# Gated cross-attention block followed by a routed two-choice expert feed-forward layer

A Trainium2 kernel in raw Bass, and a series of changes to it. Each change is traced through the code, then its result is given.

The kernel takes 4,096 rows in 32 tiles and runs one software-pipelined schedule, `SLOTS`, in which SP, Pool, ACT, PE and DVE each issue their own part of every slot. The attention half splits each tile into two units of eight heads and produces `x1`, the normalised rows in `xn2_dram`, the router logits, and per-expert row lists in `list_dram`. From slot `FFN` on, `ffn(j)` processes 71 list tiles: Pool gathers rows into `xg` (the first five from slot `FFN - 2`), PE multiplies by the weights of the expert that the tile belongs to, ACT and DVE split and square the intermediates, and Pool scatters the scaled results into `y_dram`. SP then loads the two results of each row and the `x1` rows, DVE adds them, and SP stores the output. Semaphores order the engines and the DMAs against each other, over rotating buffers such as `xg` (6), `y_sb` (4), `ys` and `x1s` (6 each).

## The inputs

The reference program's inputs, by name, type and shape:

~~~text
x: float32 [4, 1024, 256]
ctx_1024: float32 [4, 77, 256]
g_xattn: float32 [1]
g_ffn: float32 [1]
L0_xattn_Wq: float32 [256, 256]
L0_xattn_Wk: float32 [256, 256]
L0_xattn_Wv: float32 [256, 256]
L0_xattn_Wo: float32 [256, 256]
L0_xattn_bq: float32 [256]
L0_xattn_bk: float32 [256]
L0_xattn_bv: float32 [256]
L0_xattn_bo: float32 [256]
L0_ffn_Wg: float32 [256, 8]
L0_ffn_W1: float32 [8, 256, 512]
L0_ffn_W2: float32 [8, 512, 256]
~~~

## The kernel

This version passes the check below. Parts that the changes do not touch are left out, as marked.

~~~python
from contextlib import ExitStack
import numpy as np
import concourse.bass as bass
from concourse import mybir
F32 = mybir.dt.float32
F32R = mybir.dt.float32r
BF16 = mybir.dt.bfloat16
I32 = mybir.dt.int32
ALU = mybir.AluOpType
ACT = mybir.ActivationFunctionType
AX = mybir.AxisListType
P = 128
B, S, D = 4, 1024, 256
KEYS = 77
HEADS, DH = 16, 16
E, H = 8, 512
EPS = 1e-5
LOW = -3e38
N = B * S
NT = N // P
DC = D // P
HC = H // P
UNITS = 2 * NT
UH = HEADS // 2
UC = UH * KEYS
QH = UH // 2
QC = QH * KEYS
KC = -(-UC // P)
UPAD = KC * P
WIN = 3
VW = DH + 1
HEAD0 = [min(P * i // KEYS, UH - WIN) for i in range(KC)]
GT = 2
NG = NT // GT
GPB = NG // B
CHOICES = 2
NJ = (CHOICES * N + E * (P - 1)) // P
TPE = N // P
SIZES = [4] * 7 + [2, 1, 1]
GROUPS = [(sum(SIZES[:i]), n) for i, n in enumerate(SIZES)]
RMAX = max(SIZES)
NB = E * TPE
BC = NB // P
YB = 6
YS = 4
FULL_AT = 16
STARTS = [0, CHOICES * FULL_AT - E, NJ]
JW = max(STARTS[1], STARTS[2] - STARTS[1])
TABLE = [47, 75]
TABLE_READ = [53, 80]
TABLE_USE = [56, 82]
FFN = UNITS
XBUF = 5
XG = 6
RL = 4
HW = 512
def constants():
# ... lines 58 to 61 left out
    parts = {
# ... lines 63 to 72 left out
        "block_w": np.concatenate([(p + c * P) // TPE * DC * H for c in range(BC)], 1),
        "fill": np.concatenate([CHOICES * N + row, 0 * row], 0).T.reshape(1, 2 * P) + 0 * p,
    }
    at, cols = {}, 0
# ... lines 77 to 79 left out
    return np.concatenate([a.astype(np.float32) for a in parts.values()], 1), at
def build(nc, x, ctx_in, g_xattn, g_ffn, wq, wk, wv, wo, bq, bk, bv, bo, wg, w1, w2, consts, out):
    _, at = constants()
    xn2_dram = nc.dram_tensor("xn2_scratch", (N, D), F32).ap()
    list_dram = nc.dram_tensor("list_scratch", (E * N, 2), F32).ap()
    x1_dram = nc.dram_tensor("x1_scratch", (N, D), F32).ap()
    y_dram = nc.dram_tensor("y_scratch", ((CHOICES * TPE + 2) * P, D), F32).ap()
    rows = lambda a: a.rearrange("(t p) d -> p t d", p=P)
    x_rows = rows(x.rearrange("b s d -> (b s) d"))
    out_rows = rows(out.rearrange("b s d -> (b s) d"))
    x1_rows = rows(x1_dram)
    y_rows = y_dram[0:CHOICES * N, :].rearrange("(k t p) d -> p t k d", k=CHOICES, p=P)
    list_blocks = list_dram.rearrange("(m k) w -> m (k w)", k=P)
    ctx = ExitStack()
    with ctx:
        def sem(name):
            return ctx.enter_context(nc.semaphore(name))
        def place(stack, name, shape, dt=F32):
            return stack.enter_context(nc.sbuf_tensor(name, shape, dt))
        cst = place(ctx, "cst", [P, at["fill"][0]])
        C = lambda name: cst[:, at[name][0]:at[name][1]]
# ... lines 101 to 123 left out
        EW = DC * H
# ... lines 125 to 144 left out
        in_first = place(ctx, "in_first", [P, BC, P], BF16)
        taken = place(ctx, "taken", [P, NB])
        onehot = place(ctx, "onehot", [P, BC, JW], BF16)
        gather_at = place(ctx, "gather_at", [P, NJ], I32)
        scatter_at = place(ctx, "scatter_at", [P, NJ], I32)
        tile_w = place(ctx, "tile_w", [P, NJ])
        dump = place(ctx, "dump", [P, JW // 2 + 1])
        expert_at = place(ctx, "expert_at", [1, NJ], I32)
        block_at = place(ctx, "block_at", [JW, 1], I32)
        lists = place(ctx, "lists", [P, P, 2])
        with ExitStack() as middle:
            khi0 = place(middle, "khi0", [P, DC, UC], F32R)
            klo0 = place(middle, "klo0", [P, DC, UC], F32R)
# ... lines 158 to 211 left out
        pair = [ctx.enter_context(nc.psum_tensor(f"pair{i}", [P, 2, HW], F32)) for i in range(4)]
# ... lines 213 to 228 left out
        v_bn1, v_bn2, v_max, v_recip, v_ones = (sem("v_" + n) for n in ("bn1", "bn2", "max", "recip", "ones"))
        t_ctx, t_k, t_v = (sem("t_" + n) for n in ("ctx", "k", "v"))
        t_xnT, t_q, t_score, t_probT, t_pv, t_attnT, t_wo, t_xn2T, t_logit = (
            sem("t_" + n) for n in ("xnT", "q", "score", "probT", "pv", "attnT", "wo", "xn2T", "logit"))
        a_tanh, a_ctxT, a_kT, a_khi = (sem("a_" + n) for n in ("tanh", "ctxT", "kT", "khi"))
        a_xnT, a_q, a_exp, a_probT, a_attnT, a_xn2T, a_whi = (
            sem("a_" + n) for n in ("xnT", "q", "exp", "probT", "attnT", "xn2T", "whi"))
        v_init, v_kblock, v_klo, v_vals, v_var1, v_sub, v_attn, v_attnT = (
            sem("v_" + n) for n in ("init", "kblock", "klo", "vals", "var1", "sub", "attn", "attnT"))
        v_x1, v_var2, v_logit, v_own = (sem("v_" + n) for n in ("x1", "var2", "logit", "own"))
        a_share, v_meta, v_route, v_places, v_gather = (
            sem(n) for n in ("a_share", "v_meta", "v_route", "v_places", "v_gather"))
        d_fill, d_block, v_tile_w, v_taken, v_dump = (sem(n) for n in ("d_fill", "d_block", "v_tile_w", "v_taken", "v_dump"))
        d_list = [sem(f"d_list{i}") for i in range(2)]
        v_onehot, t_block, v_block, v_scatter, t_lists = (
            sem(n) for n in ("v_onehot", "t_block", "v_block", "v_scatter", "t_lists"))
        d_y, v_sum = [sem(f"d_y{i}") for i in range(2)], sem("v_sum")
        d_ys = [sem(f"d_ys{i}") for i in range(YB)]
        d_out = [sem(f"d_out{i}") for i in range(YB)]
        v_counters, t_rank = sem("v_counters"), sem("t_rank")
        d_xg = [sem(f"d_xg{i}") for i in range(XG)]
        t_xgT, t_h, t_hT, t_y = (sem("t_" + n) for n in ("xgT", "h", "hT", "y"))
        a_xgT, a_relu, a_hT, a_y = (sem("a_" + n) for n in ("xgT", "relu", "hT", "y"))
        v_xgT, v_hsq, v_hT = (sem("v_" + n) for n in ("xgT", "hsq", "hT"))
        SLOTS = range(-9, TABLE_USE[1] + 2)
        UB = UNITS // B
        EARLY, LATE = SLOTS[0] + 1, -4
        def tile_at(s, lag):
            t, odd = divmod(s - lag, 2)
            return t if not odd and 0 <= t < NT else None
        def group_at(s, lead):
            g, off = divmod(s + lead, 2 * GT)
            return g if not off and 0 <= g < NG else None
# ... lines 262 to 271 left out
        def route_at(s, lag):
            for r, (t0, n) in enumerate(GROUPS):
                if s == 2 * (t0 + n - 1) + 9 + lag:
                    return r
# ... lines 276 to 290 left out
        list_stores = plan_list_stores()
        def sum_after(t):
            t0, n = next(g for g in GROUPS if g[0] <= t < sum(g))
            return min(NJ, max(STARTS[1] + E, CHOICES * (t0 + n) + E - 1))
        def plan_sums():
            at_tile = {}
            for t in range(NT):
                j = max(sum_after(t) + 4, max(at_tile) + 1 if at_tile else 0)
                at_tile[j] = t
            return at_tile
        sum_at = plan_sums()
        def table_at(s, lag):
            for ph in range(2):
                if s == TABLE[ph] + lag:
                    return ph
        table_read = lambda s: TABLE_READ.index(s) if s in TABLE_READ else None
        table_use = lambda s: TABLE_USE.index(s) if s in TABLE_USE else None
        ffn_at = lambda s: s - FFN - 3 if s >= FFN else None
        FFN_REST = range(ffn_at(SLOTS[-1]) + 1, NJ + 2)
        def w2_piece(s, lag):
            k, odd = divmod(s - UNITS + 17 - lag, 2)
            return k if not odd and 0 <= k < E else None
        def value_step(s):
            for b in range(B):
                at_slots = [-7, -6, -4, -2, -1] if b == 0 else [UB * b - k for k in (15, 11, 7, 4, 3)]
                if s in at_slots:
                    return b * KC + at_slots.index(s)
        def key_step(s):
            for b in range(B):
                for c in range(DC):
                    if s == (c - 5 if b == 0 else UB * b - 12 + 4 * c):
                        return b, c
        def key_split(s):
            step = key_step(s)
            if step and step[0] == 0:
                return step
            step = key_step(s - 1)
            return step if step and step[0] else None
        def weight_piece(s):
            return s // 5 if s % 5 == 2 and 0 <= s // 5 < E else None
        def unit(u):
            return u if 0 <= u < UNITS else None
        def shared_steps(s):
            steps = (("xn2T", xn2T_tile(s)), ("logit", logit_tile(s)), ("count", count_group(s)),
                     ("block", table_at(s, 3)), ("lists", table_use(s)),
                     ("attnT", attnT_tile(s)), ("wo", wo_tile(s)), ("xnT", xnT_group(s)), ("q", q_group(s)), ("value", value_step(s)))
            return [step for step in steps if step[1] is not None]
# ... lines 338 to 345 left out
        def route_plan(s):
            plan = []
            for lag in reversed(range(len(route_steps))):
                r = route_at(s, lag)
                if r is not None:
                    plan += [name and (name, r) for name in route_steps[lag] if r or name != "opened"]
            return plan
        route_order = [step for s in SLOTS for step in route_plan(s) if step]
        routed_at = {step: n + 2 for n, step in enumerate(route_order)}
        ROUTED = 1 + len(route_order)
        x1_stores = [GT * len(range(i, NG, XBUF)) for i in range(XBUF)]
        def part_of(w, e):
            return w[:, e * EW:(e + 1) * EW]
        def key_block(b, c):
            return (kT[:, c, b * KEYS:(b + 1) * KEYS].unsqueeze(1).broadcast_to([P, UH, KEYS]),
                    C("kmask").unsqueeze(2).broadcast_to([P, UH, KEYS]))
        def ctx_copies(c):
            return (ctxT[:, c, :, :].rearrange("p b (r k) -> p b r k", k=KEYS),
                    bank[c][:, 0:B * KEYS].rearrange("p (b k) -> p b k", k=KEYS).unsqueeze(2).broadcast_to([P, B, 3, KEYS]))
        block = ctx.enter_context(nc.Block())
        @block.sync
        def _(sp):
            sp.dma_start(cst[:, :], consts[:, 0:at["fill"][0]]).then_inc(d_const, 16)
            sp.dma_start(wk_sb[:, :, :], wk.rearrange("(c p) n -> p c n", p=P)).then_inc(d_wk, 16)
            def load_x(g):
                if g >= XBUF:
                    sp.wait_ge(d_x1[g % XBUF], 16 * GT * (g // XBUF))
                    sp.wait_ge(a_xn2, GT * (g - XBUF + 1))
                sp.dma_start(xs[g % XBUF][:, :, :], x_rows[:, GT * g:GT * g + GT, :]).then_inc(d_x[g % XBUF], 16)
            load_x(0)
            sp.dma_start(bo_sb[:, :], bo.partition_broadcast(P)).then_inc(d_bo, 16)
            sp.dma_start(wq_sb[:, :, :], wq.rearrange("(c p) n -> p c n", p=P)).then_inc(d_wq, 16)
            for c in range(DC):
                sp.dma_start(bq_sb[:, c:c + 1], bq[c * P:(c + 1) * P].unsqueeze(1)).then_inc(d_bq, 16)
            load_x(1)
            sp.dma_start(wo_sb[:, :, :], wo.rearrange("(c p) n -> p c n", p=P)).then_inc(d_wo, 16)
            sp.dma_start(wg_sb[:, :, :], wg.rearrange("(c p) n -> p c n", p=P)).then_inc(d_wo, 16)
            for g in range(2, XBUF):
                load_x(g)
            def load_w1(k):
                if k >= 2:
                    sp.wait_ge(p_wlo, k - 1)
                sp.dma_start(raw[k % 2][:, :].rearrange("p (c n) -> p c n", c=DC),
                             w1[k].rearrange("(c p) n -> p c n", p=P)).then_inc(d_raw[k % 2], 16)
            load_w1(0)
            load_w1(1)
            for m in range(0, NB, P):
                sp.dma_start(list_blocks[m:m + P, :], consts[:, at["fill"][0]:at["fill"][1]]).then_inc(d_fill, 16)
            def load_w2(k):
                if k < 2:
                    sp.wait_ge(p_wlo, E - 1 + k)
                else:
                    sp.wait_ge(v_w2lo, k - 1)
                sp.dma_start(raw[k % 2][:, :].rearrange("p (c n) -> p c n", c=HC),
                             w2[k].rearrange("(c p) n -> p c n", p=P)).then_inc(d_raw[k % 2], 16)
            for s in SLOTS:
# ... lines 402 to 411 left out
                if t is not None:
                    sp.wait_ge(v_x1, t + 1)
                    sp.dma_start(x1_rows[:, t, :], xs[t // GT % XBUF][:, t % GT, :]).then_inc(d_x1[t // GT % XBUF], 16)
                t = norm2_apply(s)
                if t is not None:
                    sp.wait_ge(a_xn2, t + 1)
                    sp.dma_start(xn2_dram[t * P:(t + 1) * P, :], xn2[:, :]).then_inc(d_xn2, 16)
                    if t % GT == GT - 1 and t // GT + XBUF < NG:
                        load_x(t // GT + XBUF)
            for i in range(XBUF):
                sp.wait_ge(d_x1[i], 16 * x1_stores[i])
            def load_sum(t):
                for i in range(2):
                    sp.wait_ge(d_y[i], 16 * len(range(i, sum_after(t), 2)))
                if t >= YB:
                    sp.wait_ge(d_out[t % YB], 16 * (t // YB))
                sp.dma_start(ys[t % YB][:, :, :], y_rows[:, t, :, :]).then_inc(d_ys[t % YB], 16)
                sp.dma_start(x1s[t % YB][:, :], x1_rows[:, t, :]).then_inc(d_ys[t % YB], 16)
            def store_sum(t):
                sp.wait_ge(v_sum, CHOICES * (t + 1))
                sp.dma_start(out_rows[:, t, :], x1s[t % YB][:, :]).then_inc(d_out[t % YB], 16)
            for t in range(YB - 1):
                load_sum(t)
            for t in range(NT):
                if t >= 1:
                    store_sum(t - 1)
                if t + YB - 1 < NT:
                    load_sum(t + YB - 1)
            store_sum(NT - 1)
            for i in range(YB):
                sp.wait_ge(d_out[i], 16 * len(range(i, NT, YB)))
        @block.gpsimd
        def _(pool):
            pool.memset(counters[:, 1, :], 1.0).then_inc(p_init, 1)
            pool.memset(exponent[:, :], -0.5).then_inc(p_init, 1)
# ... lines 447 to 453 left out
            def link(ins):
                own[0] += 1
                ins.then_inc(p_own, 1)
                pool.wait_ge(p_own, own[0])
            def scales(mv, ve, rs, nr, done):
                n = ve.shape[1]
                link(pool.tensor_scalar(ve, mv[:, :, 1], EPS, None, ALU.add))
                link(pool.tensor_tensor(rs, ve, exponent[:, 0:n], ALU.pow))
                for i in range(n):
                    ins = pool.tensor_scalar(nr[:, i:i + 1], mv[:, i, 0:1], rs[:, i:i + 1], -1.0, ALU.mult, ALU.mult)
                ins.then_inc(done, 1)
            def gather(i):
                if i >= XG:
                    pool.wait_ge(t_xgT, i - XG + 1)
                pool.wait_ge(v_gather, 1 + (i >= STARTS[1]))
                pool.indirect_dma_start(xg[i % XG][:, :], None, xn2_dram[0:P * (FULL_AT if i < STARTS[1] else NT), :],
                                        bass.IndirectOffsetOnAxis(ap=gather_at[:, i:i + 1], axis=0)).then_inc(d_xg[i % XG], 16)
            def ffn(j):
                i = j + 2 + XG
                if XG - 1 <= i < NJ:
                    if i == STARTS[1]:
                        pool.wait_ge(d_xn2, 16 * NT)
                    gather(i)
                i = j - 2
                if 0 <= i < NJ:
                    pool.wait_ge(a_y, i + 1)
                    if i >= 2:
                        pool.wait_ge(d_y[i % 2], 16 * (i // 2))
                    pool.indirect_dma_start(y_dram[:, :], bass.IndirectOffsetOnAxis(ap=scatter_at[:, i:i + 1], axis=0),
                                            y_sb[i % YS][:, :], None).then_inc(d_y[i % 2], 16)
            for s in SLOTS:
                t = norm2_stats(s)
                if t is not None:
                    pool.wait_ge(v_var2, t + 1)
                    pool.wait_ge(a_xn2, t)
                    scales(mv2[:, :].unsqueeze(1), ve2[:, :], rs2[:, :], nr2[:, :], p_nr2)
                g = norm1_stats(s)
                if g is not None:
# ... lines 492 to 494 left out
                step = key_split(s)
                if step and step[0]:
                    b, c = step
                    n = DC * (b - 1) + c
                    pool.wait_ge(v_klo, DC)
                    pool.wait_ge(a_khi, DC + n + 1)
                    pool.tensor_tensor(klo[b % 2][:, c, :], kblock[:, :, :].rearrange("p h k -> p (h k)"),
                                       khi[b % 2][:, c, :].bitcast(F32), ALU.subtract).then_inc(p_klo, 1)
                step = key_step(s)
                if step and step[0]:
                    b, c = step
                    pool.wait_ge(p_klo, DC * (b - 1) + c)
                    pool.wait_ge(v_klo, DC)
                    pool.tensor_tensor(kblock[:, :, :], *key_block(b, c), ALU.mult).then_inc(p_kblock, 1)
                if s == EARLY:
                    pool.wait_ge(a_wq, 1)
# ... lines 511 to 525 left out
                if g is not None:
                    pool.wait_ge(a_xn, g + 1)
                    pool.wait_ge(v_bo, 1)
                    bo_b = bo_sb[:, :].unsqueeze(1).broadcast_to([P, GT, D])
                    pool.tensor_tensor(xs[g % XBUF][:, :, :], xs[g % XBUF][:, :, :], bo_b, ALU.add).then_inc(p_xb, 1)
                k = weight_piece(s)
                if k is not None:
# ... lines 533 to 535 left out
                for r, t, k in list_stores[s]:
                    pool.wait_ge(d_fill, 16 * BC)
                    pool.wait_ge(v_meta, 1)
                    pool.wait_ge(v_route, max(routed_at["at", r], routed_at["weight1", r]))
                    pool.indirect_dma_start(
                        list_dram[:, :], bass.IndirectOffsetOnAxis(ap=list_at[:, k, t:t + 1], axis=0),
                        meta[:, t, k, :], None).then_inc(d_list[phase_of(t)], 16)
                ph = table_read(s)
                if ph is not None:
                    pool.wait_ge(d_list[ph], 16 * CHOICES * (FULL_AT if ph == 0 else NT - FULL_AT))
                    pool.wait_ge(v_block, ph + 1)
                    n = STARTS[ph + 1] - STARTS[ph]
                    pool.indirect_dma_start(lists[0:n, :, :].rearrange("p k w -> p (k w)"), None, list_blocks[:, :],
                                            bass.IndirectOffsetOnAxis(ap=block_at[0:n, 0:1], axis=0)).then_inc(d_block, 16)
                if s == FFN - 2:
                    pool.wait_ge(t_score, UNITS)
                    pool.wait_ge(d_xn2, 16 * FULL_AT)
                if FFN - 2 <= s <= FFN:
                    for i in range(2 * (s - FFN + 2), min(XG - 1, 2 * (s - FFN + 3))):
                        gather(i)
                if ffn_at(s) is not None:
                    ffn(ffn_at(s))
            for j in FFN_REST:
                ffn(j)
        @block.scalar
        def _(act):
            act.dma_start(ctx_sb[:, :, :], ctx_in.rearrange("b k d -> k b d")).then_inc(d_ctx, 16)
# ... lines 563 to 569 left out
            act.wait_ge(d_bq, 16 * DC)
            def ffn(j):
                i = j - 2
                if 0 <= i < NJ:
                    act.wait_ge(t_y, i + 1)
                    act.wait_ge(v_tile_w, 1 + (i >= STARTS[1]))
                    if i >= YS:
                        act.wait_ge(d_y[i % 2], 16 * ((i - YS) // 2 + 1))
                    act.activation(y_sb[i % YS][:, :], bank[5][:, 0:D], ACT.Copy,
                                   scale=tile_w[:, i:i + 1]).then_inc(a_y, 1)
                if 0 <= j < NJ:
                    act.wait_ge(t_hT, j + 1)
                    if j >= 2:
                        act.wait_ge(t_y, j - 1)
                    act.activation(hThi[j % 2][:, :, :].rearrange("p c n -> p (c n)"), bank[2 + j % 2][:, :],
                                   ACT.Copy).then_inc(a_hT, 1)
                i = j + 2
                if 0 <= i < NJ:
                    act.wait_ge(t_h, i + 1)
                    act.wait_ge(v_hsq, i)
                    act.activation(hrelu[:, :], bank[i % 2][:, :], ACT.Relu).then_inc(a_relu, 1)
                i = j + 3
                if i < NJ:
                    act.wait_ge(t_xgT, i + 1)
                    if i >= 2:
                        act.wait_ge(t_h, i - 1)
                    act.activation(xgThi[i % 2][:, :, :].rearrange("p c n -> p (c n)"), bank[4][:, 0:D],
                                   ACT.Copy).then_inc(a_xgT, 1)
            for s in SLOTS:
                u = unit(s - 1)
                if u is not None:
                    if u >= 2:
                        act.wait_ge(t_pv, u - 1)
                    act.wait_ge(t_probT, 2 * u + 1)
                    act.activation(probT[u % 2][:, 0:3, :].rearrange("p c n -> p (c n)"), t_bank[0][:, 0:3 * P],
                                   ACT.Copy).then_inc(a_probT, 1)
# ... lines 606 to 694 left out
                    act.activation(part_of(w1hi, k), raw[k % 2][:, :], ACT.Copy).then_inc(a_whi, 1)
                k = w2_piece(s, 0)
                if k is not None:
                    if k == 0:
                        act.wait_ge(t_v, B * KC)
                        act.wait_ge(p_wqo, 2)
                        act.wait_ge(p_klo, DC * (B - 1))
                        act.wait_ge(v_ctxT, 1)
                        act.wait_ge(v_bvw, 1)
                    act.wait_ge(d_raw[k % 2], 16 * (E // 2 + k // 2 + 1))
                    act.activation(part_of(w2hi, k), raw[k % 2][:, :], ACT.Copy).then_inc(a_w2hi, 1)
                if ffn_at(s) is not None:
                    ffn(ffn_at(s))
            for j in FFN_REST:
                ffn(j)
        @block.tensor
        def _(pe):
            def three_pass(dst, hi_l, lo_l, hi_r, lo_r, n):
                passes = [(l, r) for l, r in ((hi_l, hi_r), (hi_l, lo_r), (lo_l, hi_r))]
                for k in range(n):
                    for i, (l, r) in enumerate(passes):
                        mm = pe.matmul(dst, l(k), r(k), start=(k == 0 and i == 0), stop=(k == n - 1 and i == 2))
                return mm
            pe.wait_ge(d_const, 16)
# ... lines 719 to 739 left out
            def take_shared():
                if shared_n[0] >= 2:
                    what, n = shared_order[shared_n[0] - 2]
                    if what == "count":
                        pe.wait_ge(v_route, routed_at["count", n])
                    else:
                        pe.wait_ge(drained_by[what], n + 1)
                shared_n[0] += 1
            weights_at = [None] * NJ
            def ffn(j):
                if 0 <= j < NJ:
                    pe.wait_ge(v_hsq, j + 1)
                    if j >= 2:
                        pe.wait_ge(v_hT, j - 1)
                    for c in range(HC):
                        mm = pe.transpose(bank[2 + j % 2][:, c * P:(c + 1) * P], hsq[j % 2][:, c * P:(c + 1) * P], ident)
                    mm.then_inc(t_hT, 1)
                i = j + 2
                if 0 <= i < NJ:
                    ph = int(i >= STARTS[1])
                    if i == 0:
                        pe.wait_ge(p_wlo, E)
                    if i == STARTS[ph]:
                        pe.wait_ge(v_places, ph + 1)
                    if (i - STARTS[ph]) % RL == 0:
                        n = min(RL, STARTS[ph + 1] - i)
                        _, weights_at[i:i + n] = nc.values_load_multi_w_load_instructions(
                            expert_at[0:1, i:i + n], engines=(mybir.EngineType.PE,), min_val=0, max_val=(E - 1) * EW,
                            skip_runtime_bounds_check_because="it is EW times a count of at most E - 1 experts")
                    pe.wait_ge(v_xgT, i + 1)
                    if i >= 2:
                        pe.wait_ge(v_hsq, i - 1)
                    w = lambda part, k: part[:, bass.ds(weights_at[i] + k * H, H)]
                    mm = three_pass(bank[i % 2][:, :], lambda k: xgThi[i % 2][:, k, :], lambda k: xgTlo[i % 2][:, k, :],
                                    lambda k: w(w1hi, k), lambda k: w(w1lo, k), DC)
                    mm.then_inc(t_h, 1)
                i = j + 3
                if i < NJ:
                    pe.wait_ge(d_xg[i % XG], 16 * (i // XG + 1))
                    if i >= 1:
                        pe.wait_ge(v_xgT, i)
                    for c in range(DC):
                        mm = pe.transpose(bank[4][:, c * P:(c + 1) * P], xg[i % XG][:, c * P:(c + 1) * P], ident)
                    mm.then_inc(t_xgT, 1)
                i = j - 1
                if 0 <= i < NJ:
                    if i == 0:
                        pe.wait_ge(v_w2lo, E)
                    pe.wait_ge(v_hT, i + 1)
                    if i >= 1:
                        pe.wait_ge(a_y, i)
                    w = lambda part, k: part[:, bass.ds(weights_at[i] + k * D, D)]
                    mm = three_pass(bank[5][:, 0:D], lambda k: hThi[i % 2][:, k, :], lambda k: hTlo[i % 2][:, k, :],
                                    lambda k: w(w2hi, k), lambda k: w(w2lo, k), HC)
                    mm.then_inc(t_y, 1)
            for s in SLOTS:
                u = unit(s + 2)
                if u is not None:
                    t, c = divmod(u, 2)
                    g = t // GT
                    if u % (2 * GT) == 0:
                        pe.wait_ge(p_q, g + 1)
                    if u % UB < DC:
                        if g < GPB:
                            pe.wait_ge(v_klo, c + 1)
                        else:
                            pe.wait_ge(p_klo, DC * (g // GPB - 1) + c + 1)
                    if u >= 2:
                        pe.wait_ge(v_sub, u - 1)
# ... lines 809 to 864 left out
                if ph is not None:
                    take_shared()
                    pe.wait_ge(d_block, 16 * (ph + 1))
                    n = STARTS[ph + 1] - STARTS[ph]
                    for i in range(2):
# ... lines 870 to 935 left out
                    at0 = P * i % KEYS
                    for d in range(DC):
                        cols = wv_sb[:, d, :].rearrange("p (c h e) -> p c (h e)", c=2, e=DH)
                        mm = pe.matmul(dst, ctxT[:, d, b, at0:at0 + P], cols[:, :, HEAD0[i] * DH:(HEAD0[i] + WIN) * DH],
                                       start=(d == 0), stop=(d == DC - 1))
                    mm.then_inc(t_v, 1)
                if ffn_at(s) is not None:
                    ffn(ffn_at(s))
            for j in FFN_REST:
                ffn(j)
        @block.vector
        def _(dve):
            own = [0]
            def link(ins):
                own[0] += 1
                ins.then_inc(v_own, 1)
                dve.wait_ge(v_own, own[0])
# ... lines 953 to 958 left out
            def route_step(name, g):
# ... lines 960 to 1014 left out
                if kind == "weight":
                    if i == 0:
                        return dve.tensor_scalar(meta[:, ts, 0, 1], scale[:, 0:n], tg[:, 1:2], None, ALU.mult)
                    return dve.tensor_tensor(meta[:, ts, 1, 1], meta[:, ts, 0, 1], share[g % 2][:, 0:n, E], ALU.mult)
            dve.tensor_copy(count[:, :], C("base")).then_inc(v_route, 1)
            dve.tensor_copy(counters[:, 0, :], C("before")).then_inc(v_counters, 1)
            dve.tensor_copy(meta[:, :, :, 0], C("to_row").rearrange("p (t k) -> p t k", k=CHOICES)).then_inc(v_meta, 1)
            dve.tensor_copy(block_b[:, :], C("block"))
            dve.tensor_copy(block_w[:, :], C("block_w"))
            def sum_rows(t):
                x1 = x1s[t % YB][:, :]
                dve.wait_ge(d_ys[t % YB], 32 * (t // YB + 1))
                for k in range(CHOICES):
                    dve.wait_ge(v_sum, CHOICES * t + k)
                    dve.tensor_tensor(x1, x1, ys[t % YB][:, k, :], ALU.add).then_inc(v_sum, 1)
            def ffn(j):
                if 0 <= j < NJ:
                    dve.wait_ge(a_hT, j + 1)
                    dve.tensor_tensor(hTlo[j % 2][:, :, :].rearrange("p c n -> p (c n)"), bank[2 + j % 2][:, :],
                                      hThi[j % 2][:, :, :].rearrange("p c n -> p (c n)").bitcast(F32),
                                      ALU.subtract).then_inc(v_hT, 1)
                i = j + 2
                if 0 <= i < NJ:
                    dve.wait_ge(a_relu, i + 1)
                    if i >= 2:
                        dve.wait_ge(t_hT, i - 1)
                    dve.tensor_tensor(hsq[i % 2][:, :], bank[i % 2][:, :], hrelu[:, :], ALU.mult).then_inc(v_hsq, 1)
                i = j + 3
                if i < NJ:
                    dve.wait_ge(a_xgT, i + 1)
                    dve.tensor_tensor(xgTlo[i % 2][:, :, :].rearrange("p c n -> p (c n)"), bank[4][:, 0:D],
                                      xgThi[i % 2][:, :, :].rearrange("p c n -> p (c n)").bitcast(F32),
                                      ALU.subtract).then_inc(v_xgT, 1)
                if j in sum_at:
                    sum_rows(sum_at[j])
            for s in SLOTS:
                if s == EARLY:
                    dve.wait_ge(d_bv, 16 * DC)
                    dve.tensor_copy(bv_wide[:, :, :], bv_sb[:, :].unsqueeze(2).broadcast_to([P, DC, P])).then_inc(v_bvw, 1)
                    dve.wait_ge(d_bo, 16)
                    dve.wait_ge(t_bo, 1)
                    dve.wait_ge(a_tanh, 1)
                    link(dve.tensor_tensor(bo_sb[:, :], bank[4][:, 0:D], bo_sb[:, :], ALU.add))
                    dve.tensor_scalar(bo_sb[:, :], bo_sb[:, :], tg[:, 0:1], None, ALU.mult).then_inc(v_bo, 1)
                    dve.wait_ge(v_init, 3)
                    dve.wait_ge(p_init, 3)
# ... lines 1061 to 1067 left out
                def route_one():
                    if plan and plan[0]:
                        dve.wait_ge(v_route, routed_at[plan[0]] - 1)
                        route_step(*plan[0]).then_inc(v_route, 1)
                    if plan:
                        plan.pop(0)
                u1 = unit(s + 1)
                if u1 is not None:
# ... lines 1076 to 1078 left out
                    dve.tensor_reduce(rowmax[:, :].rearrange("p (j h) -> p j h", j=2), scores, AX.X,
                                      ALU.max).then_inc(v_max, 1)
                route_one()
                t2 = norm2_stats(s)
# ... lines 1083 to 1098 left out
                if t is not None:
                    dve.wait_ge(t_logit, t + 1)
                    dve.tensor_copy(logits[:, t, 0:E], shared_place["logit", t][:, 0:E]).then_inc(v_logit, 1)
                u = unit(s - 1)
                if u is not None:
# ... lines 1104 to 1117 left out
                if u is not None:
# ... lines 1119 to 1121 left out
                    dve.tensor_tensor(attn[:, c * P:(c + 1) * P].rearrange("p (h e) -> p h e", e=DH),
                                      pv[:, :, 0:DH], recip[:, :].unsqueeze(2).broadcast_to([P, UH, DH]),
                                      ALU.mult).then_inc(v_attn, 1)
                ph = table_at(s, 3)
                if ph is not None:
# ... lines 1127 to 1129 left out
                    if ph:
                        dve.wait_ge(d_block, 16)
                    if ph == 0:
                        dve.tensor_scalar(taken[:, :], src[:, 2 * P:2 * P + NB], -float(2 ** 20), None, ALU.mult).then_inc(v_taken, 1)
                    dve.tensor_copy(expert_at[:, STARTS[ph]:STARTS[ph + 1]], src[0:1, P:P + n]).then_inc(v_places, 1)
                    dve.tensor_copy(block_at[0:n, :], src[0:n, 0:1]).then_inc(v_block, 1)
                ph = table_use(s)
                if ph is not None:
                    js = slice(STARTS[ph], STARTS[ph + 1])
                    n = STARTS[ph + 1] - STARTS[ph]
                    src = shared_place["lists", ph]
                    dve.wait_ge(t_lists, ph + 1)
                    dve.tensor_scalar(dump[:, 0:n // 2], src[:, 1:n:2], float(CHOICES * N), float(P), ALU.is_ge,
                                      ALU.mult).then_inc(v_dump, 1)
                    dve.tensor_copy(tile_w[:, js], src[:, P:P + n]).then_inc(v_tile_w, 1)
                    dve.tensor_copy(scatter_at[:, STARTS[ph]:STARTS[ph + 1]:2], src[:, 0:n:2])
                    dve.wait_ge(v_dump, ph + 1)
                    dve.tensor_tensor(scatter_at[:, STARTS[ph] + 1:STARTS[ph + 1]:2], src[:, 1:n:2], dump[:, 0:n // 2],
                                      ALU.add).then_inc(v_scatter, 1)
                    dve.wait_ge(v_scatter, ph + 1)
                    dve.tensor_scalar(gather_at[:, js], scatter_at[:, js], N - 1, None, ALU.bitwise_and).then_inc(v_gather, 1)
                route_one()
                t = attnT_tile(s)
                if t is not None:
                    dve.wait_ge(a_attnT, t + 1)
# ... lines 1155 to 1162 left out
                if t is not None:
# ... lines 1164 to 1166 left out
                    dve.scalar_tensor_tensor(out=x1, in0=shared_place["wo", t][:, 0:D], scalar=tg[:, 0:1], in1=x1,
                                             op0=ALU.mult, op1=ALU.add).then_inc(v_x1, 1)
                n = value_step(s)
                if n is not None:
# ... lines 1171 to 1176 left out
                    dve.tensor_tensor(heads[:, :, HEAD0[i]:HEAD0[i] + WIN, 0:DH],
                                      shared_place["value", n][:, 0:2 * WIN * DH].rearrange("p (c w e) -> p c w e", c=2, e=DH),
                                      mask.unsqueeze(1).unsqueeze(3).broadcast_to([P, 2, WIN, DH]), ALU.mult).then_inc(v_vals, 1)
                route_one()
                step = key_step(s)
                if step and step[0] == 0:
                    c = step[1]
                    dve.wait_ge(a_kT, c + 1)
                    dve.wait_ge(v_klo, c)
                    dve.tensor_tensor(kblock[:, :, :], *key_block(0, c), ALU.mult).then_inc(v_kblock, 1)
                    dve.wait_ge(a_khi, c + 1)
                    dve.tensor_tensor(klo[0][:, c, :], kblock[:, :, :].rearrange("p h k -> p (h k)"),
# ... lines 1189 to 1192 left out
                if ph is not None:
# ... lines 1194 to 1203 left out
                    else:
                        dve.wait_ge(v_taken, 1)
                        link(dve.tensor_tensor(order[:, :], order[:, :], taken[:, :], ALU.add))
                    link(dve.tensor_tensor(own_order[:, :, :], order[:, :].rearrange("p (c q) -> p c q", q=P),
# ... lines 1208 to 1215 left out
                if ph is not None:
# ... lines 1217 to 1222 left out
                    dve.tensor_tensor(onehot[:, :, :], spot[:, :].unsqueeze(2).broadcast_to([P, BC, JW]),
                                      C("slot").unsqueeze(1).broadcast_to([P, BC, JW]), ALU.is_equal).then_inc(v_onehot, 1)
                k = w2_piece(s, 1)
                if k is not None:
                    if k == 0:
                        dve.wait_ge(t_pv, UB * (B - 1))
                        dve.wait_ge(p_klo, DC * (B - 1))
                    if k == E // 2 - 1:
                        dve.wait_ge(t_xnT, NG)
                    if k == E // 2:
                        dve.wait_ge(t_q, NG)
                        dve.wait_ge(p_q, NG)
                    dve.wait_ge(a_w2hi, k + 1)
                    dve.tensor_tensor(part_of(w2lo, k), raw[k % 2][:, :], part_of(w2hi, k).bitcast(F32),
                                      ALU.subtract).then_inc(v_w2lo, 1)
                if ffn_at(s) is not None:
                    ffn(ffn_at(s))
            for j in FFN_REST:
                ffn(j)
            for j in sorted(sum_at):
                if j not in FFN_REST:
                    sum_rows(sum_at[j])
_INS = ["x", "ctx_1024", "g_xattn", "g_ffn", "L0_xattn_Wq", "L0_xattn_Wk", "L0_xattn_Wv", "L0_xattn_Wo",
        "L0_xattn_bq", "L0_xattn_bk", "L0_xattn_bv", "L0_xattn_bo", "L0_ffn_Wg", "L0_ffn_W1", "L0_ffn_W2"]
def kernel(**inputs):
# ... lines 1248 to 1253 left out
    for name in _INS:
        a = _np.ascontiguousarray(inputs[name])
        arrays[f"in_{name}"] = a
        args.append(nc.dram_tensor(f"in_{name}", a.shape, _mybir.dt.from_np(a.dtype), kind="ExternalInput").ap())
    table = constants()[0]
    arrays["in_constants"] = table
    args.append(nc.dram_tensor("in_constants", table.shape, _mybir.dt.float32, kind="ExternalInput").ap())
    args.append(nc.dram_tensor("out", (B, S, D), _mybir.dt.float32, kind="ExternalOutput").ap())
# ... lines 1262 to 1265 left out
~~~

## The check

Each version is built for the chip and then run in the instruction-level simulator with its race detector on. The run must end, and the outputs must be finite and agree with the reference within bounds. A version can fail by a data race (a PSUM bank conflict among them), a semaphore race, a deadlock, NaN or inf, wrong values, a read of memory that it has not written, or a refusal by the build. The simulator fills memory that was never written with NaN and refuses most reads of bytes that still belong to an earlier tile.

## Change 1, to the kernel above

~~~diff
--- before.py
+++ after.py
@@ -244,6 +244,7 @@
             sem(n) for n in ("v_onehot", "t_block", "v_block", "v_scatter", "t_lists"))
         d_y, v_sum = [sem(f"d_y{i}") for i in range(2)], sem("v_sum")
         d_ys = [sem(f"d_ys{i}") for i in range(YB)]
+        d_x1s = [sem(f"d_x1s{i}") for i in range(YB)]
         d_out = [sem(f"d_out{i}") for i in range(YB)]
         v_counters, t_rank = sem("v_counters"), sem("t_rank")
         d_xg = [sem(f"d_xg{i}") for i in range(XG)]
@@ -299,6 +300,9 @@
                 at_tile[j] = t
             return at_tile
         sum_at = plan_sums()
+        def y_load_at(t):
+            free = [j + 1 for j in sum_at if sum_at[j] == t - YB]
+            return max([sum_after(t) + 3] + free)
         def table_at(s, lag):
             for ph in range(2):
                 if s == TABLE[ph] + lag:
@@ -420,24 +424,30 @@
                         load_x(t // GT + XBUF)
             for i in range(XBUF):
                 sp.wait_ge(d_x1[i], 16 * x1_stores[i])
-            def load_sum(t):
+            def load_x1(t):
+                if t >= YB:
+                    sp.wait_ge(d_out[t % YB], 16 * (t // YB))
+                sp.dma_start(x1s[t % YB][:, :], x1_rows[:, t, :]).then_inc(d_x1s[t % YB], 16)
+            def load_y(t):
                 for i in range(2):
                     sp.wait_ge(d_y[i], 16 * len(range(i, sum_after(t), 2)))
                 if t >= YB:
-                    sp.wait_ge(d_out[t % YB], 16 * (t // YB))
+                    sp.wait_ge(v_sum, CHOICES * (t - YB + 1))
                 sp.dma_start(ys[t % YB][:, :, :], y_rows[:, t, :, :]).then_inc(d_ys[t % YB], 16)
-                sp.dma_start(x1s[t % YB][:, :], x1_rows[:, t, :]).then_inc(d_ys[t % YB], 16)
             def store_sum(t):
                 sp.wait_ge(v_sum, CHOICES * (t + 1))
                 sp.dma_start(out_rows[:, t, :], x1s[t % YB][:, :]).then_inc(d_out[t % YB], 16)
-            for t in range(YB - 1):
-                load_sum(t)
-            for t in range(NT):
-                if t >= 1:
-                    store_sum(t - 1)
-                if t + YB - 1 < NT:
-                    load_sum(t + YB - 1)
-            store_sum(NT - 1)
+            sp.wait_ge(v_logit, NT)
+            for t in range(YB):
+                load_x1(t)
+            for j in range(max(sum_at) + 2):
+                if j - 1 in sum_at:
+                    store_sum(sum_at[j - 1])
+                if j - 3 in sum_at and sum_at[j - 3] + YB < NT:
+                    load_x1(sum_at[j - 3] + YB)
+                for t in range(NT):
+                    if y_load_at(t) == j:
+                        load_y(t)
             for i in range(YB):
                 sp.wait_ge(d_out[i], 16 * len(range(i, NT, YB)))
         @block.gpsimd
@@ -482,6 +492,8 @@
                     pool.indirect_dma_start(y_dram[:, :], bass.IndirectOffsetOnAxis(ap=scatter_at[:, i:i + 1], axis=0),
                                             y_sb[i % YS][:, :], None).then_inc(d_y[i % 2], 16)
             for s in SLOTS:
+                if s > FFN:
+                    ffn(ffn_at(s))
                 t = norm2_stats(s)
                 if t is not None:
                     pool.wait_ge(v_var2, t + 1)
@@ -596,6 +608,8 @@
                     act.activation(xgThi[i % 2][:, :, :].rearrange("p c n -> p (c n)"), bank[4][:, 0:D],
                                    ACT.Copy).then_inc(a_xgT, 1)
             for s in SLOTS:
+                if s > FFN:
+                    ffn(ffn_at(s))
                 u = unit(s - 1)
                 if u is not None:
                     if u >= 2:
@@ -703,7 +717,7 @@
                         act.wait_ge(v_bvw, 1)
                     act.wait_ge(d_raw[k % 2], 16 * (E // 2 + k // 2 + 1))
                     act.activation(part_of(w2hi, k), raw[k % 2][:, :], ACT.Copy).then_inc(a_w2hi, 1)
-                if ffn_at(s) is not None:
+                if s == FFN:
                     ffn(ffn_at(s))
             for j in FFN_REST:
                 ffn(j)
@@ -793,6 +807,8 @@
                                     lambda k: w(w2hi, k), lambda k: w(w2lo, k), HC)
                     mm.then_inc(t_y, 1)
             for s in SLOTS:
+                if s > FFN:
+                    ffn(ffn_at(s))
                 u = unit(s + 2)
                 if u is not None:
                     t, c = divmod(u, 2)
@@ -939,7 +955,7 @@
                         mm = pe.matmul(dst, ctxT[:, d, b, at0:at0 + P], cols[:, :, HEAD0[i] * DH:(HEAD0[i] + WIN) * DH],
                                        start=(d == 0), stop=(d == DC - 1))
                     mm.then_inc(t_v, 1)
-                if ffn_at(s) is not None:
+                if s == FFN:
                     ffn(ffn_at(s))
             for j in FFN_REST:
                 ffn(j)
@@ -1023,7 +1039,8 @@
             dve.tensor_copy(block_w[:, :], C("block_w"))
             def sum_rows(t):
                 x1 = x1s[t % YB][:, :]
-                dve.wait_ge(d_ys[t % YB], 32 * (t // YB + 1))
+                dve.wait_ge(d_ys[t % YB], 16 * (t // YB + 1))
+                dve.wait_ge(d_x1s[t % YB], 16 * (t // YB + 1))
                 for k in range(CHOICES):
                     dve.wait_ge(v_sum, CHOICES * t + k)
                     dve.tensor_tensor(x1, x1, ys[t % YB][:, k, :], ALU.add).then_inc(v_sum, 1)
@@ -1048,6 +1065,8 @@
                 if j in sum_at:
                     sum_rows(sum_at[j])
             for s in SLOTS:
+                if s > FFN:
+                    ffn(ffn_at(s))
                 if s == EARLY:
                     dve.wait_ge(d_bv, 16 * DC)
                     dve.tensor_copy(bv_wide[:, :, :], bv_sb[:, :].unsqueeze(2).broadcast_to([P, DC, P])).then_inc(v_bvw, 1)
@@ -1235,7 +1254,7 @@
                     dve.wait_ge(a_w2hi, k + 1)
                     dve.tensor_tensor(part_of(w2lo, k), raw[k % 2][:, :], part_of(w2hi, k).bitcast(F32),
                                       ALU.subtract).then_inc(v_w2lo, 1)
-                if ffn_at(s) is not None:
+                if s == FFN:
                     ffn(ffn_at(s))
             for j in FFN_REST:
                 ffn(j)
~~~

The change splits `load_sum` into `load_x1` and `load_y` with a new `d_x1s` semaphore, replans SP's order from `sum_at`, and adds or moves `ffn` calls to the top of later slots on four engines. Two things are to be checked: whether every engine, Pool included, issues `ffn(j)` exactly once per `j`, and whether the memory of `x1s` is free once `v_logit` reaches `NT`.

From slot 64 on `ffn_at(s)` is `s - 67`, so slots 65 to 83 carry `j` from -2 to 16. ACT, PE and DVE get the call under `if s > FFN:` at the top, and their end call is narrowed to `if s == FFN:`. Pool gets the same top call, but its end call still reads `if ffn_at(s) is not None:`. Pool therefore runs these 19 `ffn(j)` twice.

In slot 65 the first `ffn(-2)` issues `gather(6)` into `xg[0]`, raising `d_xg[0]` from 16 to 32 on completion. The second issues `gather(6)` into `xg[0]` again. Its wait, `t_xgT` at 1, is already met, and Pool waits on no `d_xg`. The Trainium skill's DMA page says that the ordering a kernel author has between two DMAs is the completion semaphore, so the two writes race. The surplus 16 also lets PE's wait for tile 12, `d_xg[0]` at 48, pass before `gather(12)` lands.

`v_logit` reaches 32 behind PE's last logit product, and SP has also waited on every `d_x1`. Neither wait concerns `xg`.

Verdict: it fails with a data race.

Result: the version failed with a data race.

~~~text
RaceCondition: Single-core race (core 0)
WRITE(xg0) without proper synchronization with prior op WRITE(xg0) that updates d_xg0 to 32, but this WRITE only waited on d_xg0 >= 16. Both are SDMA packets (numbered per (queue, engine) ring, over the whole run, in the order their producers registered them): prior is packets on SWDGE queue 0 (qPoolDynamic) engines 0,1,2,3,4,5,6,7,8,9,10,11,12,13,14,15 (#56 on engine 0); current is packets on SWDGE queue 0 (qPoolDynamic) engines 0,1,2,3,4,5,6,7,8,9,10,11,12,13,14,15 (#58 on engine 0): same ring (engine 0), but no packet from #56 up to (not including) #58 carries DMB or WB, and a bit on the la [cut]
[cut]
~~~

## Change 2, to the kernel above

This one passes the check and is taken as given; a later change starts from it.

~~~diff
--- before.py
+++ after.py
@@ -466,7 +466,7 @@
                 if i >= XG:
                     pool.wait_ge(t_xgT, i - XG + 1)
                 pool.wait_ge(v_gather, 1 + (i >= STARTS[1]))
-                pool.indirect_dma_start(xg[i % XG][:, :], None, xn2_dram[0:P * (FULL_AT if i < STARTS[1] else NT), :],
+                pool.indirect_dma_start(xg[i % XG][:, :], None, xn2_dram[:, :],
                                         bass.IndirectOffsetOnAxis(ap=gather_at[:, i:i + 1], axis=0)).then_inc(d_xg[i % XG], 16)
             def ffn(j):
                 i = j + 2 + XG
@@ -698,7 +698,6 @@
                     if k == 0:
                         act.wait_ge(t_v, B * KC)
                         act.wait_ge(p_wqo, 2)
-                        act.wait_ge(p_klo, DC * (B - 1))
                         act.wait_ge(v_ctxT, 1)
                         act.wait_ge(v_bvw, 1)
                     act.wait_ge(d_raw[k % 2], 16 * (E // 2 + k // 2 + 1))
~~~

## Change 3, to the kernel above

This one passes the check and is taken as given; a later change starts from it.

~~~diff
--- before.py
+++ after.py
@@ -244,6 +244,7 @@
             sem(n) for n in ("v_onehot", "t_block", "v_block", "v_scatter", "t_lists"))
         d_y, v_sum = [sem(f"d_y{i}") for i in range(2)], sem("v_sum")
         d_ys = [sem(f"d_ys{i}") for i in range(YB)]
+        d_x1s = [sem(f"d_x1s{i}") for i in range(YB)]
         d_out = [sem(f"d_out{i}") for i in range(YB)]
         v_counters, t_rank = sem("v_counters"), sem("t_rank")
         d_xg = [sem(f"d_xg{i}") for i in range(XG)]
@@ -299,6 +300,9 @@
                 at_tile[j] = t
             return at_tile
         sum_at = plan_sums()
+        def y_load_at(t):
+            free = [j + 1 for j in sum_at if sum_at[j] == t - YB]
+            return max([sum_after(t) + 3] + free)
         def table_at(s, lag):
             for ph in range(2):
                 if s == TABLE[ph] + lag:
@@ -420,24 +424,30 @@
                         load_x(t // GT + XBUF)
             for i in range(XBUF):
                 sp.wait_ge(d_x1[i], 16 * x1_stores[i])
-            def load_sum(t):
+            def load_x1(t):
+                if t >= YB:
+                    sp.wait_ge(d_out[t % YB], 16 * (t // YB))
+                sp.dma_start(x1s[t % YB][:, :], x1_rows[:, t, :]).then_inc(d_x1s[t % YB], 16)
+            def load_y(t):
                 for i in range(2):
                     sp.wait_ge(d_y[i], 16 * len(range(i, sum_after(t), 2)))
                 if t >= YB:
-                    sp.wait_ge(d_out[t % YB], 16 * (t // YB))
+                    sp.wait_ge(v_sum, CHOICES * (t - YB + 1))
                 sp.dma_start(ys[t % YB][:, :, :], y_rows[:, t, :, :]).then_inc(d_ys[t % YB], 16)
-                sp.dma_start(x1s[t % YB][:, :], x1_rows[:, t, :]).then_inc(d_ys[t % YB], 16)
             def store_sum(t):
                 sp.wait_ge(v_sum, CHOICES * (t + 1))
                 sp.dma_start(out_rows[:, t, :], x1s[t % YB][:, :]).then_inc(d_out[t % YB], 16)
-            for t in range(YB - 1):
-                load_sum(t)
-            for t in range(NT):
-                if t >= 1:
-                    store_sum(t - 1)
-                if t + YB - 1 < NT:
-                    load_sum(t + YB - 1)
-            store_sum(NT - 1)
+            sp.wait_ge(v_logit, NT)
+            for t in range(YB):
+                load_x1(t)
+            for j in range(max(sum_at) + 2):
+                if j - 1 in sum_at:
+                    store_sum(sum_at[j - 1])
+                if j - 3 in sum_at and sum_at[j - 3] + YB < NT:
+                    load_x1(sum_at[j - 3] + YB)
+                for t in range(NT):
+                    if y_load_at(t) == j:
+                        load_y(t)
             for i in range(YB):
                 sp.wait_ge(d_out[i], 16 * len(range(i, NT, YB)))
         @block.gpsimd
@@ -482,6 +492,8 @@
                     pool.indirect_dma_start(y_dram[:, :], bass.IndirectOffsetOnAxis(ap=scatter_at[:, i:i + 1], axis=0),
                                             y_sb[i % YS][:, :], None).then_inc(d_y[i % 2], 16)
             for s in SLOTS:
+                if s > FFN:
+                    ffn(ffn_at(s))
                 t = norm2_stats(s)
                 if t is not None:
                     pool.wait_ge(v_var2, t + 1)
@@ -553,7 +565,7 @@
                 if FFN - 2 <= s <= FFN:
                     for i in range(2 * (s - FFN + 2), min(XG - 1, 2 * (s - FFN + 3))):
                         gather(i)
-                if ffn_at(s) is not None:
+                if s == FFN:
                     ffn(ffn_at(s))
             for j in FFN_REST:
                 ffn(j)
@@ -596,6 +608,8 @@
                     act.activation(xgThi[i % 2][:, :, :].rearrange("p c n -> p (c n)"), bank[4][:, 0:D],
                                    ACT.Copy).then_inc(a_xgT, 1)
             for s in SLOTS:
+                if s > FFN:
+                    ffn(ffn_at(s))
                 u = unit(s - 1)
                 if u is not None:
                     if u >= 2:
@@ -703,7 +717,7 @@
                         act.wait_ge(v_bvw, 1)
                     act.wait_ge(d_raw[k % 2], 16 * (E // 2 + k // 2 + 1))
                     act.activation(part_of(w2hi, k), raw[k % 2][:, :], ACT.Copy).then_inc(a_w2hi, 1)
-                if ffn_at(s) is not None:
+                if s == FFN:
                     ffn(ffn_at(s))
             for j in FFN_REST:
                 ffn(j)
@@ -793,6 +807,8 @@
                                     lambda k: w(w2hi, k), lambda k: w(w2lo, k), HC)
                     mm.then_inc(t_y, 1)
             for s in SLOTS:
+                if s > FFN:
+                    ffn(ffn_at(s))
                 u = unit(s + 2)
                 if u is not None:
                     t, c = divmod(u, 2)
@@ -939,7 +955,7 @@
                         mm = pe.matmul(dst, ctxT[:, d, b, at0:at0 + P], cols[:, :, HEAD0[i] * DH:(HEAD0[i] + WIN) * DH],
                                        start=(d == 0), stop=(d == DC - 1))
                     mm.then_inc(t_v, 1)
-                if ffn_at(s) is not None:
+                if s == FFN:
                     ffn(ffn_at(s))
             for j in FFN_REST:
                 ffn(j)
@@ -1023,7 +1039,8 @@
             dve.tensor_copy(block_w[:, :], C("block_w"))
             def sum_rows(t):
                 x1 = x1s[t % YB][:, :]
-                dve.wait_ge(d_ys[t % YB], 32 * (t // YB + 1))
+                dve.wait_ge(d_ys[t % YB], 16 * (t // YB + 1))
+                dve.wait_ge(d_x1s[t % YB], 16 * (t // YB + 1))
                 for k in range(CHOICES):
                     dve.wait_ge(v_sum, CHOICES * t + k)
                     dve.tensor_tensor(x1, x1, ys[t % YB][:, k, :], ALU.add).then_inc(v_sum, 1)
~~~

## Change 4, on top of change 2

~~~diff
--- before.py
+++ after.py
@@ -83,7 +83,7 @@
     xn2_dram = nc.dram_tensor("xn2_scratch", (N, D), F32).ap()
     list_dram = nc.dram_tensor("list_scratch", (E * N, 2), F32).ap()
     x1_dram = nc.dram_tensor("x1_scratch", (N, D), F32).ap()
-    y_dram = nc.dram_tensor("y_scratch", ((CHOICES * TPE + 2) * P, D), F32).ap()
+    y_dram = nc.dram_tensor("y_scratch", (CHOICES * N + P, D), F32).ap()
     rows = lambda a: a.rearrange("(t p) d -> p t d", p=P)
     x_rows = rows(x.rearrange("b s d -> (b s) d"))
     out_rows = rows(out.rearrange("b s d -> (b s) d"))
@@ -148,7 +148,6 @@
         gather_at = place(ctx, "gather_at", [P, NJ], I32)
         scatter_at = place(ctx, "scatter_at", [P, NJ], I32)
         tile_w = place(ctx, "tile_w", [P, NJ])
-        dump = place(ctx, "dump", [P, JW // 2 + 1])
         expert_at = place(ctx, "expert_at", [1, NJ], I32)
         block_at = place(ctx, "block_at", [JW, 1], I32)
         lists = place(ctx, "lists", [P, P, 2])
@@ -238,7 +237,7 @@
         v_x1, v_var2, v_logit, v_own = (sem("v_" + n) for n in ("x1", "var2", "logit", "own"))
         a_share, v_meta, v_route, v_places, v_gather = (
             sem(n) for n in ("a_share", "v_meta", "v_route", "v_places", "v_gather"))
-        d_fill, d_block, v_tile_w, v_taken, v_dump = (sem(n) for n in ("d_fill", "d_block", "v_tile_w", "v_taken", "v_dump"))
+        d_fill, d_block, v_tile_w, v_taken = (sem(n) for n in ("d_fill", "d_block", "v_tile_w", "v_taken"))
         d_list = [sem(f"d_list{i}") for i in range(2)]
         v_onehot, t_block, v_block, v_scatter, t_lists = (
             sem(n) for n in ("v_onehot", "t_block", "v_block", "v_scatter", "t_lists"))
@@ -698,6 +697,7 @@
                     if k == 0:
                         act.wait_ge(t_v, B * KC)
                         act.wait_ge(p_wqo, 2)
+                        act.wait_ge(p_klo, DC * (B - 1))
                         act.wait_ge(v_ctxT, 1)
                         act.wait_ge(v_bvw, 1)
                     act.wait_ge(d_raw[k % 2], 16 * (E // 2 + k // 2 + 1))
@@ -1138,13 +1138,8 @@
                     n = STARTS[ph + 1] - STARTS[ph]
                     src = shared_place["lists", ph]
                     dve.wait_ge(t_lists, ph + 1)
-                    dve.tensor_scalar(dump[:, 0:n // 2], src[:, 1:n:2], float(CHOICES * N), float(P), ALU.is_ge,
-                                      ALU.mult).then_inc(v_dump, 1)
+                    dve.tensor_copy(scatter_at[:, js], src[:, 0:n]).then_inc(v_scatter, 1)
                     dve.tensor_copy(tile_w[:, js], src[:, P:P + n]).then_inc(v_tile_w, 1)
-                    dve.tensor_copy(scatter_at[:, STARTS[ph]:STARTS[ph + 1]:2], src[:, 0:n:2])
-                    dve.wait_ge(v_dump, ph + 1)
-                    dve.tensor_tensor(scatter_at[:, STARTS[ph] + 1:STARTS[ph + 1]:2], src[:, 1:n:2], dump[:, 0:n // 2],
-                                      ALU.add).then_inc(v_scatter, 1)
                     dve.wait_ge(v_scatter, ph + 1)
                     dve.tensor_scalar(gather_at[:, js], scatter_at[:, js], N - 1, None, ALU.bitwise_and).then_inc(v_gather, 1)
                 route_one()
~~~

The change shrinks `y_dram` to one block of `P` spare rows, drops `dump` so that `scatter_at` is copied straight from the lists, and restores ACT's `p_klo` wait. Two things are to be checked: whether every index in `scatter_at` lies inside the smaller `y_dram`, and whether two scatters that may be in flight together never write the same row of it.

A fill entry at list position k is `CHOICES * N + row`, which is 8192 + k, at most 8319. Real entries stay below `CHOICES * N`. The new `y_dram` has 8192 + 128 = 8320 rows, so every index in `scatter_at` lies inside it.

Pool's scatter i waits for `d_y[i % 2]` at `16 * (i // 2)`. That proves scatter i - 2 and the earlier ones of its parity; no wait of Pool covers scatter i - 1. Neighbouring scatters can therefore be in flight together. In the version it starts from, `dump` adds `P` to the fill entries of odd columns, so neighbours use two different spare blocks. The plain `tensor_copy` sends both to row 8192 + k.

The 71 lists hold 9,088 entries for 8,192 choices, so 896 are fill, spread over partly filled and empty blocks. Two neighbouring short tiles write the same spare row, and no wait of the second covers the first: a write-write race on `y_dram`. `y_rows` stops at row 8191, so a chip's output would not suffer; the race rule is what breaks.

Verdict: it fails with a data race.

Result: the version failed with a data race.

~~~text
RaceCondition: Single-core race (core 0)
WRITE(y_scratch) without proper synchronization with prior op WRITE(y_scratch) that updates d_y0 to 496, but this WRITE only waited on d_y0 >= 480. Both are SDMA packets (numbered per (queue, engine) ring, over the whole run, in the order their producers registered them): prior is packet #201 on SWDGE queue 0 (qPoolDynamic) engine 9; current is packet #202 on SWDGE queue 0 (qPoolDynamic) engine 9: same ring (engine 9), but no packet from #201 up to (not including) #202 carries DMB or WB, and a bit on the later packet itself orders nothing before it. Remedy: DMB or WB on the earlier packet (or  [cut]
[cut]
~~~

## Change 5, on top of change 3

~~~diff
--- before.py
+++ after.py
@@ -1065,6 +1065,8 @@
                 if j in sum_at:
                     sum_rows(sum_at[j])
             for s in SLOTS:
+                if s > FFN:
+                    ffn(ffn_at(s))
                 if s == EARLY:
                     dve.wait_ge(d_bv, 16 * DC)
                     dve.tensor_copy(bv_wide[:, :, :], bv_sb[:, :].unsqueeze(2).broadcast_to([P, DC, P])).then_inc(v_bvw, 1)
@@ -1252,7 +1254,7 @@
                     dve.wait_ge(a_w2hi, k + 1)
                     dve.tensor_tensor(part_of(w2lo, k), raw[k % 2][:, :], part_of(w2hi, k).bitcast(F32),
                                       ALU.subtract).then_inc(v_w2lo, 1)
-                if ffn_at(s) is not None:
+                if s == FFN:
                     ffn(ffn_at(s))
             for j in FFN_REST:
                 ffn(j)
~~~

The change moves DVE's `ffn` call to the top of each slot after `FFN`, where the other engines already have theirs. Two things are to be checked: whether `v_gather`, `v_places` and `v_tile_w`, now raised after `ffn` in DVE's slot, still arrive without a circular wait, and whether the `a_hT`, `a_relu` and `a_xgT` counts that `ffn` awaits are reachable without DVE's later work of that slot.

In slots 65 to 82 the `ffn` calls need only first counts: `v_places` 1 from DVE's slot 50, `v_gather` 1 and `v_tile_w` 1 from slot 56. DVE raises `v_places` to 2 in slot 78 and the other two in slot 82. Pool's `gather(24)`, in `ffn(16)` of slot 83, is the first to need `v_gather` at 2. PE needs `v_places` at 2 for j = 22 and ACT needs `v_tile_w` at 2 for j = 26, both in `FFN_REST`. DVE's slot 82 stands behind `ffn(15)`, which asks for none of these, so no circle forms.

DVE's `ffn(j)` awaits `a_hT` j + 1, `a_relu` j + 3 and `a_xgT` j + 4. ACT's `ffn(j)` raises them after PE's `ffn(j)`, both at slot tops. From DVE those two need, besides the first counts above and the `v_w2lo` that is complete in slot 62, `v_hsq` up to j + 2, `v_hT` j and `v_xgT` j + 3, these three given by DVE's `ffn(j - 1)`. In the kernel above, DVE's slot s already stands behind ACT's and PE's `ffn` calls ending slot s - 1, so nothing they issue through s - 1 needs it. Sums begin at j = 36, outside the slots.

Verdict: it passes the check.

Result: the version passed the check.

## Change 6, on top of change 5

~~~diff
--- before.py
+++ after.py
@@ -432,8 +432,9 @@
                 for i in range(2):
                     sp.wait_ge(d_y[i], 16 * len(range(i, sum_after(t), 2)))
                 if t >= YB:
-                    sp.wait_ge(v_sum, CHOICES * (t - YB + 1))
+                    sp.wait_ge(d_out[t % YB], 16 * (t // YB))
                 sp.dma_start(ys[t % YB][:, :, :], y_rows[:, t, :, :]).then_inc(d_ys[t % YB], 16)
+                sp.dma_start(x1s[t % YB][:, :], x1_rows[:, t, :]).then_inc(d_ys[t % YB], 16)
             def store_sum(t):
                 sp.wait_ge(v_sum, CHOICES * (t + 1))
                 sp.dma_start(out_rows[:, t, :], x1s[t % YB][:, :]).then_inc(d_out[t % YB], 16)
~~~

The change makes `load_y` wait on `d_out` instead of `v_sum` and adds to it a load of `x1s` that also increments `d_ys`. Two things are to be checked: whether `load_y` can pass its `d_out` wait in SP's planned order, and whether the counts that `sum_rows` awaits on `d_ys` and `d_x1s` prove that every transfer into `ys` and `x1s` has landed.

For t of 6 and above, `load_y(t)` waits for `d_out[t % YB]` at `16 * (t // YB)`, the store of tile t - 6. `y_load_at(t)` is at least one past the `j` of that tile's sum, and within each `j` SP issues `store_sum(sum_at[j - 1])` before the `load_y` loop. The store is already ahead in SP's order, so this wait can pass.

`load_x1(0)` writes `x1s[0]` right after the `v_logit` wait and raises `d_x1s[0]` to 16. `load_y(0)`, planned at 32 + 3 = 35, waits only on the two `d_y` counts, because 0 is below `YB`. It then writes `x1s[0]` again, signalling `d_ys[0]`. SP waits on `d_x1s` nowhere, and the Trainium skill's DMA page states that data descriptors on one queue may finish out of order. The two writes of `x1s[0]` race.

A second fault follows: each tile now adds 32 to `d_ys`, but `sum_rows` awaits 16 per tile. DVE can add before `ys` has landed, or have its sum overwritten by the reload. SP puts no wait between its two DMAs of `load_y(0)`, so the first fault does not depend on when DVE passes that wait.

Verdict: it fails with a data race.

Result: the version failed with a data race.

~~~text
RaceCondition: Single-core race (core 0)
WRITE(x1s0) without proper synchronization with prior op WRITE(x1s0) that updates d_x1s0 to 16, but this WRITE only waited on d_x1s0 >= 0. Both are SDMA packets (numbered per (queue, engine) ring, over the whole run, in the order their producers registered them): prior is packets on HWDGE queue of SP (qSPDynamicHW) engines 0,1,2,3,4,5,6,7,8,9,10,11,12,13,14,15 (#106 on engine 0); current is packets on HWDGE queue of SP (qSPDynamicHW) engines 0,1,2,3,4,5,6,7,8,9,10,11,12,13,14,15 (#113 on engine 0): same ring (engine 0), but no packet from #106 up to (not including) #113 carries DMB or WB, and  [cut]
[cut]
~~~
